# A change to a kernel

A Trainium2 kernel in raw Bass. Each change is traced through the code before it is run; then its result is given, and at the end why.

## The inputs

From the reference program:

~~~python
kernel_name = 'mk_xattn_ffn_d2_seqx_r4_003c7b'
~~~

The reference program's inputs, by name, type and shape:

~~~text
x: float32 [16, 112, 256]
ctx_512: float32 [16, 375, 128]
L0_xattn_Wq: float32 [256, 256]
L0_xattn_Wkv: float32 [512, 128]
L0_xattn_Wo: float32 [256, 256]
L0_ffn_router_w: float32 [8, 256]
L0_ffn_w1: float32 [8, 512, 256]
L0_ffn_b1: float32 [8, 512]
L0_ffn_w2: float32 [8, 256, 512]
L0_ffn_b2: float32 [8, 256]
L1_xattn_ln1_g: float32 [256]
L1_xattn_ln1_b: float32 [256]
L1_xattn_ln2_g: float32 [256]
L1_xattn_ln2_b: float32 [256]
L1_xattn_a1_wq: float32 [16, 256, 32]
L1_xattn_a1_wk: float32 [16, 256, 32]
L1_xattn_a1_wv: float32 [16, 256, 32]
L1_xattn_a1_li1_w: float32 [512, 256]
L1_xattn_a1_li1_b: float32 [256]
L1_xattn_a1_lnx_g: float32 [256]
L1_xattn_a1_lnx_b: float32 [256]
L1_xattn_a1_lny_g: float32 [256]
L1_xattn_a1_lny_b: float32 [256]
L1_xattn_a1_ln3_g: float32 [256]
L1_xattn_a1_ln3_b: float32 [256]
L1_xattn_a1_li2_w: float32 [256, 1024]
L1_xattn_a1_li2_b: float32 [1024]
L1_xattn_a1_li3_w: float32 [1024, 256]
L1_xattn_a1_li3_b: float32 [256]
L1_xattn_a2_wq: float32 [16, 256, 32]
L1_xattn_a2_wk: float32 [16, 128, 32]
L1_xattn_a2_wv: float32 [16, 128, 32]
L1_xattn_a2_li1_w: float32 [512, 256]
L1_xattn_a2_li1_b: float32 [256]
L1_xattn_a2_lnx_g: float32 [256]
L1_xattn_a2_lnx_b: float32 [256]
L1_xattn_a2_lny_g: float32 [128]
L1_xattn_a2_lny_b: float32 [128]
L1_xattn_a2_ln3_g: float32 [256]
L1_xattn_a2_ln3_b: float32 [256]
L1_xattn_a2_li2_w: float32 [256, 1024]
L1_xattn_a2_li2_b: float32 [1024]
L1_xattn_a2_li3_w: float32 [1024, 256]
L1_xattn_a2_li3_b: float32 [256]
L1_ffn_Wg: float32 [256, 8]
L1_ffn_w1: float32 [256, 1024]
L1_ffn_w2: float32 [1024, 256]
~~~

## The kernel

This version passes the check below. Parts that the changes do not touch are left out, as marked.

~~~python
from contextlib import ExitStack
import numpy as np
import concourse.bass as bass
from concourse import mybir
from concourse.alu_op_type import AluOpType as ALU
F32 = mybir.dt.float32
U32 = mybir.dt.uint32
ACT = mybir.ActivationFunctionType
AX = mybir.AxisListType
P = 128
B, S, C = 16, 112, 256
L, D = 375, 128
# ... lines 13 to 15 left out
H = 16
EPS = 1e-5
class Counter:
    def __init__(self, nc, name, per=1, step=1, items=B, follows=None):
        self.sem = follows.sem if follows else nc.alloc_semaphore(name)
        self.base = follows.base + follows.items * follows.per * follows.step if follows else 0
        self.per, self.step, self.items = per, step, items
    def __call__(self, item, k=None):
        return self.sem, self.value(item, k)
    def due(self, item, k=None):
        value = self.value(item, k)
        return not isinstance(value, int) or value > self.base
    def value(self, item, k=None):
        return item * (self.per * self.step) + (self.base + (self.per if k is None else k) * self.step)
def pipelined(eng, body, items, ahead=0, behind=0, peel=0):
    first, last = behind + 1, items - max(ahead, peel)
    if last - first < 2:
        first = last = items
    for it in range(-ahead, first):
        body(it)
    if last > first:
        with eng.Fori(first, last) as it:
            body(it)
    for it in range(last, items + behind):
        body(it)
def has(item, items=B):
# ... lines 42 to 47 stand in the diff
    def before(self, index, item):
        it = item - self.jobs[index][0]
        for back in range(1, 2 * len(self.jobs) + 1):
            wrap, at = divmod(index - back, len(self.jobs))
            distance, counter, k = self.jobs[at]
            other = it + distance if wrap == 0 else it + (wrap + distance)
            if has(other, self.items):
                return counter, other, k
        return None
def constants():
    p = np.arange(P)
    parts = dict(
        ident=np.eye(P), ones=np.ones((P, P)),
        mask0=(p[:, None] // 16 % 2 == np.arange(2)[None, :]) * (16.0 ** -0.5),
        mask1=(p[:, None] // 32 == np.arange(4)[None, :]) * (32.0 ** -0.5),
        before=(p[:, None] < p[None, :]) * 1.0,
        after=(p[:, None] > p[None, :S]) * 1.0,
        powm=np.full((P, 1), -0.5), eps=np.full((P, 1), EPS),
        iota=np.tile(np.arange(40.0), (P, 1)),
        down=np.tile(E - np.arange(float(E)), (P, 1)),
        region=np.tile(float(ROOM) * np.arange(E), (P, 1)),
        steps=np.tile(float(P) * np.arange(B * S // P), (P, 1)))
# ... lines 70 to 82 left out
FB = F1 // P
GB = 4
GROUPS = B // GB
GS = GB * S
CONST_AT, CONST = constants()
COLS = [("a1_lnx_g", 2), ("a1_lnx_b", 2), ("a1_lny_g", 2), ("a1_lny_b", 2), ("a1_ln3_g", 2), ("a1_ln3_b", 2),
        ("a1_li2_b", 8), ("a2_lnx_g", 2), ("a2_lnx_b", 2), ("a2_lny_g", 1), ("a2_lny_b", 1), ("a2_ln3_g", 2),
        ("a2_ln3_b", 2), ("a2_li2_b", 8)]
# ... lines 91 to 104 left out
def program(nc, t, out):
    te, ve, ae, ge, se = nc.tensor, nc.vector, nc.scalar, nc.gpsimd, nc.sync
    with ExitStack() as ctx:
# ... lines 108 to 123 left out
        sums = sb("sums", [S, B * H])
        rsum = sb("rsum", [S, H])
        nmax = sb("nmax", [S, H])
# ... lines 127 to 138 left out
        class Ring:
            def __init__(self, **jobs):
                assert len(jobs) % 3 == 0
                self.at = {name: n for n, name in enumerate(jobs)}
                self.turns = [Turns(B, list(jobs.values())[i::3]) for i in range(3)]
            def bank(self, name):
                return psum[:, 4 + self.at[name] % 3, :]
            def place(self, name, b):
                n = self.at[name]
                last = self.turns[n % 3].before(n // 3, b)
                if last:
                    te.wait_ge(*last[0](*last[1:]))
# ... lines 151 to 158 left out
        def pool_gate():
            ge.tensor_tensor(junk2[:, word("gpsimd")], k["eps"][0:1, :], k["eps"][0:1, :], ALU.add)
        class Norm:
            def __init__(self, tag, rows_=S, blocks=1, follows=None):
                self.rows, self.blocks = rows_, blocks
                self.buf = sb(tag + "_stat", [rows_, blocks * 10])
                b = self.buf
                self.sixes = b[:, 0:6 * blocks].rearrange("p (n s) -> p n s", n=blocks)
                self.mv = b[:, 6 * blocks:8 * blocks].rearrange("p (n s) -> p n s", n=blocks)
                self.veps, self.rstd = b[:, 8 * blocks:9 * blocks], b[:, 9 * blocks:10 * blocks]
                c = lambda name, per=1: Counter(nc, tag + "_" + name, per,
                                                follows=follows and follows.counters[name])
                self.counters = dict(bn=c("bn"), mv=c("mv"), rs=c("rs", 2), xh=c("xh"))
                self.c_bn, self.c_mv, self.c_rs, self.c_xh = self.counters.values()
# ... lines 173 to 188 left out
            def power(self, b):
                r, n = self.rows, self.blocks
                ge.wait_ge(*self.c_mv(b))
                ge.tensor_tensor(self.veps, self.mv[:, :, 1], k["eps"][0:r, :].broadcast_to([r, n]),
                                 ALU.add).then_inc(self.c_rs.sem, 1)
# ... lines 194 to 213 left out
        class Cross:
            def __init__(self, tag, dh, wq, wk, wv, by_act, ctx_step=16, follows=None):
                self.BY_ACT, self.dh, self.wq, self.wk, self.wv = by_act, dh, wq, wk, wv
                self.ways = 32 // dh
                self.chunks = n = H * dh // P
                (self.Q, self.KT, self.Vx, self.PT, self.xh, self.xT, self.OT, self.ctxT, self.cx, self.cxh,
                 self.Rs) = carve(
                    work, (P, 4, S), (P, n, L), (LK, 2000), (LK, 2, 12, S), (S, C), (P, CB, S), (P, n, S),
                    (P, L), (LK, NK, D), (LK, NK, D), (P, 512))
                self.V = self.Vx[:, 0:4 * NK * P].rearrange("p (c n m) -> p c n m", c=4, n=NK)
                (self.Pr,) = carve(wa1[:, 3072:6072], (S, 8, L))
                self.RT = self.Rs[:, 0:n * S].rearrange("p (c s) -> p c s", c=n)
                self.counters = {}
                def c(name, per=1, step=1):
                    old = follows.counters[name] if follows and name in follows.counters else None
                    self.counters[name] = Counter(nc, tag + "_" + name, per, step, follows=old)
                    return self.counters[name]
                self.c = c
                self.ctx = c("ctx", 1, ctx_step)
                self.xt, self.xtv, self.qp, self.q = c("xt"), c("xtv"), c("qp", 2), c("q", 2)
                self.kp, self.kt, self.vp, self.v = (c(x, n) for x in ("kp", "kt", "vp", "v"))
                self.s, self.mx, self.e = c("s", 8), c("mx", 8), c("e", H)
                self.tr, self.pv = c("tr", 12), c("pv", 4)
                self.ptv, self.pta = c("ptv", 12 - len(self.BY_ACT)), c("pta", len(self.BY_ACT))
                self.rcp, self.sp, self.ro, self.rv, self.on = c("rcp"), c("sp"), c("ro"), c("rv"), c("on")
# ... lines 239 to 261 left out
            def numerators(self, b, p):
# ... lines 263 to 265 left out
                for i in range(2):
                    r = 2 * (p % 2) + i
                    ae.activation(self.Pr[:, 2 * (p % 4) + i, :], psS[0:S, r, 0:L], ACT.Exp,
                                  bias=nmax[:, 2 * p + i:2 * p + i + 1],
                                  accum_out=sums[:, bass.ds(b * H + self.head(p // 2, r), 1)]).then_inc(self.e.sem, 1)
# ... lines 271 to 333 left out
            def reciprocals(self, b):
# ... lines 335 to 337 left out
                ve.reciprocal(rsum[:, :], sums[:, bass.ds(b * H, H)]).then_inc(self.rcp.sem, 1)
            def spread_reciprocals(self, b):
# ... lines 340 to 343 left out
                ge.tensor_copy(self.Rs[0:S, 0:H * self.dh].rearrange("p (h d) -> p h d", h=H),
                               rsum[:, :].unsqueeze(2).broadcast_to([S, H, self.dh])).then_inc(self.sp.sem, 1)
# ... lines 346 to 392 left out
        def add_residual0(b, bank):
            ve.wait_ge(*wo_p(b))
            ve.tensor_tensor(X[:, b, :], bank[0:S, 0:C], X[:, b, :], ALU.add).then_inc(res0.sem, 1)
# ... lines 396 to 425 left out
        def pick(b, which):
# ... lines 427 to 429 left out
            m, src = ((m_1, lg), (m_2, lg_2))[which]
            n = 5 * which
            if which == 0:
# ... lines 433 to 436 left out
            step(n + 2, ve.scalar_tensor_tensor(cand0, src, m, k["down"][0:S, :], ALU.is_equal, ALU.mult))
            step(n + 3, ve.tensor_reduce(cm0, cand0, AX.X, ALU.max))
            step(n + 4, ve.tensor_tensor(both[:, which, :], cand0, cm0.broadcast_to([S, E]), ALU.is_equal))
            if which == 0:
                step(n + 5, ve.scalar_tensor_tensor(lg_2, both[:, 0, :], -3.0e38, lg, ALU.mult, ALU.add))
            else:
                step(n + 5, ve.tensor_tensor(chosen, both[:, 0, :], both[:, 1, :], ALU.add))
# ... lines 444 to 448 left out
        def assign_slots(b, bank):
# ... lines 450 to 453 left out
            step(1, ve.tensor_tensor(pos0, bank[0:S, 0:E], next_slot, ALU.add))
            step(2, ve.tensor_tensor(next_slot, bank[0:S, E:2 * E], next_slot, ALU.add))
            step(3, ve.tensor_tensor(prod0, both, pos0.unsqueeze(1).broadcast_to([S, TOP, E]), ALU.mult))
            step(4, ve.tensor_reduce(posk0, prod0, AX.X, ALU.add))
# ... lines 458 to 484 left out
        def a0_tensor(it):
            if is_first(it + 1):
# ... lines 487 to 543 left out
        def a0_vector(it):
            for g in range(4):
# ... lines 546 to 548 left out
                if g == 0 and has(it + 1):
                    if is_first(it + 1):
                        ve.wait_ge(*s_x(0))
                    if is_first(it):
# ... lines 553 to 605 left out
        def a0_sync(it):
# ... lines 607 to 610 left out
            if is_first(it + 1):
# ... lines 612 to 617 left out
        class Chain:
            def __init__(self, tag, eng):
                self.c, self.n, self.eng = Counter(nc, tag), 0, eng
# ... lines 621 to 635 left out
        def top_two(step):
            iota8 = k["iota"][0:S, 0:E].unsqueeze(1).broadcast_to([S, B, E])
            src = LG[:, :, :]
            for m, oh in ((m1, oh1), (m2, oh2)):
                step(ve.tensor_reduce(m, src, AX.X, ALU.max))
                step(ve.tensor_tensor(eq, src, over_e(m), ALU.is_equal))
                step(ve.scalar_tensor_tensor(cand, eq, -100.0, iota8, ALU.mult, ALU.add))
                step(ve.tensor_reduce(cm, cand, AX.X, ALU.min))
                step(ve.tensor_tensor(oh, cand, over_e(cm), ALU.is_equal))
                if oh is oh1:
                    step(ve.scalar_tensor_tensor(lg2, oh1, -3.0e38, LG[:, :, :], ALU.mult, ALU.add))
                    src = lg2
        def route_vector():
# ... lines 649 to 658 left out
            step(ve.tensor_reduce(nt, over, AX.X, ALU.add))
            step(ve.tensor_tensor_scan(ntc, k["ones"][0:S, 0:E], nt, 0.0, ALU.mult, ALU.add))
            step(ve.tensor_tensor(past, k["iota"][0:1, :].unsqueeze(2).broadcast_to([1, 40, E]),
                                  ntc[0:1, :].unsqueeze(1).broadcast_to([1, 40, E]), ALU.is_ge))
            step(ve.tensor_reduce(eidf, past, AX.X, ALU.add))
            step(ve.tensor_tensor(past_nt, past, nt[0:1, :].unsqueeze(1).broadcast_to([1, 40, E]), ALU.mult))
            step(ve.tensor_reduce(done_, past_nt, AX.X, ALU.add))
            step(ve.tensor_tensor(row, k["iota"][0:1, :], done_, ALU.subtract))
            step(ve.tensor_scalar(row, row, float(P), None, ALU.mult))
            step(ve.scalar_tensor_tensor(row, eidf, float(ROOM), row, ALU.mult, ALU.add))
# ... lines 669 to 674 left out
            step(ve.scalar_tensor_tensor(gap, start, -float(P), k["region"][0:S, :], ALU.mult, ALU.add))
# ... lines 676 to 679 left out
            step(ve.tensor_reduce(off, in_gap, AX.X, ALU.add))
# ... lines 681 to 683 left out
            step(ve.tensor_scalar(p12[:, 0, :], p12[:, 1, :], 1.0, None, ALU.add))
# ... lines 685 to 695 left out
        XA, XO, hT, hid, wq2, wk2, wv2, a2_li1, a2_li2, a2_li3, f1w, f2w = carve(
            arena, (S, B, C), (S, B, C), (P, CB, B * S), (P, FB, GS), (P, CB, 512), (P, 1, 512), (P, 1, 512),
            (P, 4, C), (P, CB, F1), (P, FB, C), (P, CB, F1), (P, FB, C))
        wq1, wk1, wv1, a1_li1, a1_li2, a1_li3 = carve(
            wa1, (P, CB, 512), (P, CB, 512), (P, CB, 512), (P, 4, C), (P, CB, F1), (P, FB, C))
# ... lines 701 to 712 left out
        def m_load(j, r, it):
            at = tile_row(j)
            if isinstance(j, int) and j == 0:
# ... lines 716 to 734 left out
        def m_weights(j, r, it):
            e = expert(ve, j)
            if isinstance(j, int) and j == 0:
# ... lines 738 to 751 left out
        def m_gelu(j, r, it):
# ... lines 753 to 756 left out
            for fb in range(F0 // P):
                ins = ae.activation(hT_[:, r, fb, :], psH[:, r, fb * P:(fb + 1) * P], ACT.Gelu,
                                    bias=b1e[:, e, fb:fb + 1])
# ... lines 760 to 769 left out
        def m_bias_down(j, r, it):
# ... lines 771 to 774 left out
            ve.tensor_tensor(yg[:, r, :], psY[:, 0:C], b2e[:, e, :], ALU.add).then_inc(m_yg.sem, 1)
# ... lines 776 to 788 left out
        def moe_sync(it):
            if is_first(it):
# ... lines 791 to 827 left out
        def gather(b):
            if isinstance(b, int) and b == 0:
# ... lines 830 to 841 left out
        def combine(b):
            for n in range(TOP):
# ... lines 844 to 847 left out
                ve.scalar_tensor_tensor(X[:, b, :], yk[:, n, :], p12[:, n, bass.ds(b, 1)], X[:, b, :],
                                        ALU.mult, ALU.add).then_inc(c_cmb.sem, 1)
        HB = 512 // P
        XH = lambda cb: slice(cb * P, (cb + 1) * P)
        class Residual:
            def __init__(self, tag, norm, xb, scaled, ln, pre):
                self.norm, self.xb, self.ln, self.pre = norm, xb, ln, pre
                self.xs = scaled
                self.xa, self.fin = Counter(nc, tag + "_xa", 3), Counter(nc, tag + "_fin", 3 if pre == "a2" else 2)
            def affine(self, b):
                if is_first(b):
# ... lines 859 to 863 left out
                ge.tensor_tensor(XA[:, b, :], self.xs, rows[self.ln + "_b"], ALU.add).then_inc(self.xa.sem, 1)
                ge.wait_ge(*self.xa(b, 2))
                pool_gate()
                ge.tensor_tensor(XO[:, b, :], XA[:, b, :], rows[self.pre + "_li1_b"], ALU.add).then_inc(self.xa.sem, 1)
            def finish(self, b, norm3):
                ge.wait_ge(*norm3.c_xh(b))
                pool_gate()
                ge.tensor_tensor(XO[:, b, :], XO[:, b, :], XA[:, b, :], ALU.add).then_inc(self.fin.sem, 1)
                ge.wait_ge(*self.fin(b, 1))
                pool_gate()
                ge.tensor_tensor(XO[:, b, :], XO[:, b, :], rows[self.pre + "_li3_b"], ALU.add).then_inc(self.fin.sem, 1)
                if self.pre == "a2":
                    ge.wait_ge(*self.fin(b, 2))
                    pool_gate()
                    ge.tensor_tensor(XO[:, b, :], XO[:, b, :], X[:, b, :], ALU.add).then_inc(self.fin.sem, 1)
        def affine_copy(dst, src, g, b_, cb):
            return ae.activation(dst, src, ACT.Identity, bias=b_[:, cb:cb + 1], scale=g[:, cb:cb + 1])
# ... lines 881 to 883 left out
        nA, nB, nC, nD = Norm("nA", follows=n0), Norm("nB", follows=nr), Norm("nC"), Norm("nD")
# ... lines 885 to 901 left out
        def u_exp(b, g):
# ... lines 903 to 905 left out
            for i in range(4):
                h = 4 * g + i
                ins = ae.activation(Pr1[:, g % 2, i * S:(i + 1) * S], psS[0:S, g % 2, i * S:(i + 1) * S], ACT.Exp,
                                    bias=nmax[:, h:h + 1], accum_out=sums[:, bass.ds(b * H + h, 1)])
# ... lines 910 to 923 left out
                             k["after"][0:S, :].unsqueeze(1).broadcast_to([S, 4, S]), ALU.mult).then_inc(u_pt.sem, 1)
# ... lines 925 to 935 left out
        def u_recip(b):
# ... lines 937 to 939 left out
            ve.reciprocal(rsum[:, :], sums[:, bass.ds(b * H, H)]).then_inc(u_rcp.sem, 1)
        def u_divide(b):
# ... lines 942 to 945 left out
            ve.tensor_tensor(On1.rearrange("p (h d) -> p h d", h=H), psO[0:S, :].rearrange("p (h d) -> p h d", h=H),
                             rsum[:, :].unsqueeze(2).broadcast_to([S, H, 32]), ALU.mult).then_inc(u_on.sem, 1)
# ... lines 948 to 996 left out
        def add_out(li, res, counter):
            def action(b, bank=psM):
                ve.wait_ge(*li(b))
                ve.wait_ge(*res.xa(b))
                ve.tensor_tensor(XO[:, b, :], bank[0:S, 0:C], XO[:, b, :], ALU.add).then_inc(counter.sem, 1)
# ... lines 1002 to 1023 left out
        def bank_free1(bank, n, b):
            last = turns1[bank].before(n, b)
            if last:
                te.wait_ge(*last[0](*last[1:]))
# ... lines 1028 to 1114 left out
                if g == 3 and has(it - 1):
                    ve.wait_ge(*u_xo(it - 1))
                    nD.statistics(it - 1, XO[:, it - 1, :])
                if g == 3 and has(it + 2):
                    ve.wait_ge(*r1.xa(it + 2, 2))
                    nC.statistics(it + 2, XA[:, it + 2, :])
                if g == 3 and has(it - 1):
                    if u_ht.due(it - 2):
                        ve.wait_ge(*u_ht(it - 2))
                    nD.apply(it - 1, XO[:, it - 1, :], xh3)
        def a1_gpsimd(it):
            if has(it + 2):
                nA.power(it + 2)
            if has(it + 3):
                gather(it + 3)
            if has(it + 2):
                nB.power(it + 2)
                r1.affine(it + 2)
            if has(it - 1):
                nD.power(it - 1)
            if has(it + 2):
                nC.power(it + 2)
# ... lines 1137 to 1143 stand in the diff
                    (("h", FB, B // GB), ("gl", FB, B // GB), ("y", GB, B // GB), ("done", 1, B)), old)]
                self.h, self.gl, self.y, self.done = self.counters
            def up(self, g, f):
                if f == 0:
                    if self.ready.due(g * GB + GB - 1):
                        te.wait_ge(*self.ready(g * GB + GB - 1))
                if self.gl.due(g, f + 1 - 4):
                    te.wait_ge(*self.gl(g, f + 1 - 4))
                for cb in range(CB):
                    ins = te.matmul(psS[:, f % 4, 0:GS], self.w1[:, cb, XH(f)], hT[:, cb, bass.ds(g * GS, GS)],
                                    start=cb == 0, stop=cb == CB - 1)
                ins.then_inc(self.h.sem, 1)
            def act(self, g, f):
                ae.wait_ge(*self.h(g, f + 1))
                if f == 0:
                    if self.y.due(g - 1):
                        ae.wait_ge(*self.y(g - 1))
                if self.bias is None:
                    ins = ae.activation(hid[:, f, :], psS[:, f % 4, 0:GS], self.func)
                else:
                    ins = ae.activation(hid[:, f, :], psS[:, f % 4, 0:GS], self.func, bias=self.bias[:, f:f + 1])
                ins.then_inc(self.gl.sem, 1)
            def down(self, g, q):
                if q == 0:
                    te.wait_ge(*self.gl(g))
                if self.done.due(g * GB + q - 2):
                    te.wait_ge(*self.done(g * GB + q - 2))
                for f in range(FB):
                    ins = te.matmul(psT[0:S, q % 2, 0:C], hid[:, f, q * S:(q + 1) * S], self.w2[:, f, :],
                                    start=f == 0, stop=f == FB - 1)
                ins.then_inc(self.y.sem, 1)
            def add(self, g, q):
                ve.wait_ge(*self.y(g, q + 1))
# ... lines 1177 to 1190 stand in the diff
            return ve.tensor_tensor(XO[:, b, :], y, XO[:, b, :], ALU.add)
        f_1 = FeedForward("f1", a1_li2, k["a1_li2_b"], a1_li3, ACT.Gelu, u_htv, add_f1)
        x2 = Cross("a2", 32, wq2, wk2, wv2, [2, 5, 8, 11], ctx_step=1, follows=x0)
        nE, nF, nG = (Norm(n, follows=old) for n, old in (("nE", nA), ("nF", nB), ("nG", nC)))
        nX = Norm("nX", LK, NK, follows=nD)
        xb2, xh4, xs2 = carve(wa1, (S, C), (S, C), (S, C))
        r2 = Residual("r2", nE, xb2, xs2, "ln2", "a2")
        s_cx = Counter(nc, "cx", 1, 16)
        v_li, v_xo, v_ht, v_htv, v_ct = (Counter(nc, "a2_" + n, follows=old) for n, old in (
            ("li", u_li), ("xo", u_xo), ("ht", u_ht), ("htv", u_htv), ("ct", u_xt)))
        def transpose_rows2(b, bank):
            te.wait_ge(*nF.c_xh(b))
            transpose_blocks(x2.xh, CB, S, bank).then_inc(x2.xt.sem, 1)
        def copy_rows2(b, bank):
            ae.wait_ge(*x2.xt(b))
            for cb in range(CB):
                ins = affine_copy(x2.xT[:, cb, :], bank[:, cb * S:(cb + 1) * S], k["a2_lnx_g"], k["a2_lnx_b"], cb)
            ins.then_inc(x2.xtv.sem, 1)
        def copy_queries2(b, half, bank):
            ve.wait_ge(*x2.qp(b, half + 1))
            if x2.s.due(b - 1, 4 * (half + 1)):
                ve.wait_ge(*x2.s(b - 1, 4 * (half + 1)))
# ... lines 1213 to 1227 left out
        ring2 = Ring(t9=(-1, *x2.third(9)), q1=(0, x2.q, 2), t10=(-1, *x2.third(10)), v1=(0, x2.v, 2),
                     t11=(-1, *x2.third(11)), r=(-1, x2.rv, 1), k2=(0, x2.kt, 3), h=(-2, v_htv, 1),
# ... lines 1230 to 1237 left out
        transpose_h2, copy_h2 = transpose_h(nG, xh4, v_ht), copy_h(v_ht, "a2", v_htv)
        def rows2_statistics(b):
            if isinstance(b, int):
                ve.wait_ge(*f_1.done(b))
            nE.statistics(b, XO[:, b, :])
        def ctx_statistics(b):
            ve.wait_ge(*s_cx(b))
            nX.statistics(b, x2.cx)
        def rows2_apply(b):
            if r2.xa.due(b - 1, 1):
                ve.wait_ge(*r2.xa(b - 1, 1))
            nE.apply(b, XO[:, b, :], xb2)
        def rows2_again(b):
            ve.wait_ge(*r2.xa(b, 2))
            nF.statistics(b, XA[:, b, :])
        def queries2_apply(b):
            if x2.xt.due(b - 1):
                ve.wait_ge(*x2.xt(b - 1))
            nF.apply(b, XA[:, b, :], x2.xh)
        def ctx_apply(b):
            if v_ct.due(b - 1):
                ve.wait_ge(*v_ct(b - 1))
# ... lines 1260 to 1265 stand in the diff
                te.wait_ge(*f_1.done(B - 1))
            for g in range(4):
                bt, gt = quads_back(it, g, 1)
                bv, gv = quads_back(it, g, 2)
                if has(it):
                    x2.scores(it, 2 * g)
# ... lines 1272 to 1277 stand in the diff
                    x2.queries(it, 1, ring2.place("q1", it))
                if g == 1 and has(it):
# ... lines 1280 to 1285 stand in the diff
                    transpose_third(x2, ring2, bt, 3 * gt + 1)
                if g == 0 and has(it):
                    x2.values(it, 1, ring2.place("v1", it))
                if g == 1 and has(it):
                    x2.values(it, 3, ring2.place("v3", it))
                if g == 2 and has(it + 1):
                    transpose_rows2(it + 1, ring2.place("x", it + 1))
                if g == 3 and has(it + 1):
# ... lines 1294 to 1299 stand in the diff
                    x2.keys(it, 2, ring2.place("k2", it))
                if g == 0 and has(it - 2):
                    transpose_h2(it - 2, ring2.place("h", it - 2))
                if g == 1 and has(it):
                    x2.keys(it, 3, ring2.place("k3", it))
                if g == 1 and has(it + 1):
                    transpose_ctx(it + 1, ring2.place("ctx", it + 1))
                if g == 2 and has(it + 1):
                    x2.keys(it + 1, 0, ring2.place("k0", it + 1))
                if g == 3 and has(it + 1):
                    x2.keys(it + 1, 1, ring2.place("k1", it + 1))
# ... lines 1311 to 1326 stand in the diff
                    copy_ctx(it + 1, ring2.bank("ctx"))
                if g == 3 and has(it + 1):
                    copy_rows2(it + 1, ring2.bank("x"))
                    x2.copy_keys(it + 1, 0, ring2.bank("k0"))
                if has(it):
                    x2.numerators(it, 2 * g)
                    x2.numerators(it, 2 * g + 1)
        def a2_vector(it):
            for g in range(4):
                bt, gt = quads_back(it, g, 1)
                if g == 0 and has(it - 1):
                    x2.reciprocals(it - 1)
                if g == 2 and later(it + 1):
                    queries2_apply(it + 1)
                if has(it):
                    x2.row_max(it, 2 * g)
                    x2.row_max(it, 2 * g + 1)
                if has(bt):
                    copy_third(x2, ring2, bt, 3 * gt)
                if g == 0 and has(it):
                    copy_queries2(it, 1, ring2.bank("q1"))
                if g == 1 and has(it):
# ... lines 1349 to 1390 left out
        def a2_sync(it):
            if has(it + 1):
                if is_first(it + 1):
                    se.wait_ge(*f_1.y(0, 1))
# ... lines 1395 to 1397 left out
        def last_group(g):
            return isinstance(g, int) and g == GROUPS - 1
        def f1_tensor(g):
            for f in range(FB):
                f_1.tensor_up(g, f)
            for q in range(GB):
                if has(g, GROUPS):
                    f_1.down(g, q)
        def f1_scalar(g):
            for f in range(FB):
                f_1.scalar_act(g, f)
            f_1.scalar_ahead(g)
        def f1_vector(g):
            if last_group(g):
                rows2_statistics(0)
                ctx_statistics(0)
                rows2_apply(0)
                rows2_again(0)
                queries2_apply(0)
                ctx_apply(0)
            for q in range(GB):
                if has(g, GROUPS):
                    f_1.add(g, q)
        def f1_gpsimd(g):
            if last_group(g):
                nE.power(0)
                nX.power(0)
                r2.affine(0)
                nF.power(0)
# ... lines 1427 to 1433 stand in the diff
        def transpose_g(b):
            te.wait_ge(*nH.c_xh(b))
            if g_tv.due(b - 1):
                te.wait_ge(*g_tv(b - 1))
            transpose_blocks(xr, CB, S).then_inc(g_t.sem, 1)
        def copy_g_static(b):
            ve.wait_ge(*g_t(b))
            ve.wait_ge(*g_ta(b))
            if g_l.due(b - 1):
                ve.wait_ge(*g_l(b - 1))
            ve.tensor_copy(xTr, psum_rows(CB, S)).then_inc(g_tv.sem, 1)
        def copy_g(b):
            ae.wait_ge(*g_t(b))
            ae.activation(hT[:, :, bass.ds(b * S, S)], psum_rows(CB, S), ACT.Copy).then_inc(g_ta.sem, 1)
        def logits_g(b):
            te.wait_ge(*g_tv(b))
            if g_lv.due(b - 1):
                te.wait_ge(*g_lv(b - 1))
            for cb in range(CB):
                ins = te.matmul(psO[0:S, 0:E], xTr[:, cb, :], wg[:, cb, :], start=cb == 0, stop=cb == CB - 1)
            ins.then_inc(g_l.sem, 1)
        def copy_logits_g(b):
            ve.wait_ge(*g_l(b))
            ve.tensor_copy(LG[:, b, :], psO[0:S, 0:E]).then_inc(g_lv.sem, 1)
        def router_statistics(b):
            ve.wait_ge(*f_2.done(b))
            nH.statistics(b, X[:, b, :])
        def router_apply(b):
            if g_t.due(b - 1):
# ... lines 1463 to 1492 stand in the diff
                    if f == 2 * q + 1 and has(g - 1, GROUPS):
# ... lines 1494 to 1501 stand in the diff
                    nH.power((g - 1) * GB + q)
        gate_w = sb("gate_w", [S, B])
        c_gd, c_ge = Counter(nc, "gd"), Counter(nc, "ge")
        gchain = Chain("gating", ve)
        g_e, = carve(work[:, 8000:9000], (S, B, E))
        g_den, g_1, g_2 = carve(work[:, 9000:10000], *[(S, B)] * 3)
        def gating_vector():
            def step(ins):
                gchain(ins)
                gchain.settle()
            if g_lv.due(B - 1):
                ve.wait_ge(*g_lv(B - 1))
            top_two(step)
            ve.tensor_tensor(g_e, LG[:, :, :], over_e(m1), ALU.subtract).then_inc(c_gd.sem, 1)
            ve.wait_ge(c_ge.sem, 1)
            step(ve.tensor_reduce(g_den, g_e, AX.X, ALU.add))
            step(ve.reciprocal(g_den, g_den))
            step(ve.tensor_tensor(g_e, g_e, over_e(g_den), ALU.mult))
            for oh, dst in ((oh1, g_1), (oh2, g_2)):
                step(ve.tensor_tensor(prod, oh, g_e, ALU.mult))
                step(ve.tensor_reduce(dst, prod, AX.X, ALU.add))
            step(ve.tensor_tensor(g_den, g_1, g_2, ALU.add))
            step(ve.tensor_scalar(g_den, g_den, float(np.finfo(np.float32).eps), None, ALU.max))
            step(ve.reciprocal(g_den, g_den))
            step(ve.tensor_tensor(g_1, g_1, g_den, ALU.mult))
            step(ve.tensor_tensor(g_2, g_2, g_den, ALU.mult))
            step(ve.tensor_tensor(gate_w[:, :], g_1, g_2, ALU.add))
        def gating_scalar():
            ae.wait_ge(c_gd.sem, 1)
# ... lines 1531 to 1537 stand in the diff
                    b = g * GB + q
                    se.wait_ge(*f_3.done(b))
                    se.dma_start(out[b, :, :], X[:, b, :]).then_inc(s_out.sem, 16)
        def f3_tensor(g):
            for f in range(FB):
                f_3.tensor_up(g, f)
            for q in range(GB):
                if has(g, GROUPS):
                    f_3.down(g, q)
        def f3_scalar(g):
            for f in range(FB):
                if f == 4 and is_first(g):
                    gating_scalar()
                f_3.scalar_act(g, f)
            f_3.scalar_ahead(g)
        def f3_vector(g):
            for q in range(GB):
                if has(g, GROUPS):
                    f_3.add(g, q)
        with nc.Block() as block:
            @block.sync
            def _(eng):
                dma = lambda dst, src, c_: eng.dma_start(dst, src).then_inc(c_.sem, 16)
# ... lines 1561 to 1569 left out
                pipelined(eng, a0_sync, B, ahead=1)
# ... lines 1571 to 1580 left out
                pipelined(eng, moe_sync, TILES // R, ahead=1, behind=1)
                eng.wait_ge(*c_cmb(B - 1))
                for n, dst in (("a2_wq", wq2), ("a2_wk", wk2), ("a2_wv", wv2), ("a2_li1", a2_li1), ("a2_li2", a2_li2),
                               ("a2_li3", a2_li3), ("f1", f1w), ("f2", f2w), ("wg", wg[:, :, :])):
                    dma(dst, blocks(t[n]), s_wa2)
                pipelined(eng, a2_sync, B, ahead=1)
                pipelined(eng, f3_sync, GROUPS)
                eng.wait_ge(*s_out(0))
            @block.tensor
            def _(eng):
                eng.wait_ge(*s_const(0))
                pipelined(eng, a0_tensor, B, ahead=1, behind=2)
                eng.wait_ge(c_idx.sem, 1)
                pipelined(eng, moe_tensor, TILES // R, ahead=1, behind=1)
                eng.wait_ge(*s_wa1(0))
                pipelined(eng, a1_tensor, B, ahead=1, behind=2)
                pipelined(eng, f1_tensor, GROUPS, ahead=1, peel=1)
                pipelined(eng, a2_tensor, B, ahead=1, behind=2)
                pipelined(eng, f2_tensor, GROUPS, ahead=1, behind=1)
                pipelined(eng, f3_tensor, GROUPS, ahead=1)
            @block.scalar
            def _(eng):
                eng.wait_ge(*s_const(0))
                pipelined(eng, a0_scalar, B, ahead=1, behind=2)
                zero_tails(eng, range(1, E, 2))
                route_scalar()
                pipelined(eng, moe_scalar, TILES // R, ahead=1)
                pipelined(eng, a1_scalar, B, ahead=1, behind=2)
                pipelined(eng, f1_scalar, GROUPS, ahead=1, peel=1)
                pipelined(eng, a2_scalar, B, ahead=1, behind=2)
                pipelined(eng, f2_scalar, GROUPS, ahead=1, behind=1)
                pipelined(eng, f3_scalar, GROUPS, ahead=1)
            @block.vector
            def _(eng):
                ve.memset(zeros, 0.0).then_inc(c_zero.sem, 1)
                ve.memset(x0.V, 0.0).then_inc(c_vz.sem, 1)
                eng.wait_ge(*s_const(0))
                ve.tensor_copy(next_slot, k["region"][0:S, :]).then_inc(c_zero.sem, 1)
                ve.wait_ge(c_zero.sem, 2)
                ve.wait_ge(c_vz.sem, 1)
                pipelined(eng, a0_vector, B, ahead=1, behind=2)
                route_vector()
                pipelined(eng, moe_vector, TILES // R, ahead=1, behind=1)
# ... lines 1624 to 1630 stand in the diff
            def _(eng):
                eng.wait_ge(*s_const(0))
                pipelined(eng, a0_gpsimd, B, ahead=1, behind=2)
                pipelined(eng, a1_gpsimd, B, ahead=3, behind=1)
                pipelined(eng, f1_gpsimd, GROUPS, peel=1)
                pipelined(eng, a2_gpsimd, B, ahead=1, behind=1, peel=2)
                pipelined(eng, f2_gpsimd, GROUPS, behind=1)
def layout(i):
    a = {n: np.asarray(v) for n, v in i.items()}
    T = lambda x, *axes: np.ascontiguousarray(np.transpose(x, axes) if axes else x.T)
    g = {n[9:]: v for n, v in a.items() if n.startswith("L1_xattn_")}
    cols = np.concatenate([T(g[n].reshape(w, P)) for n, w in COLS], 1)
    heads = lambda w: T(w, 1, 0, 2).reshape(w.shape[1], H * w.shape[2])
    d = dict(x=a["x"], const=CONST, cols=cols, rows=np.stack([g[n] for n in ROWS]),
             ctx=a["ctx_512"], ctxT=T(a["ctx_512"], 0, 2, 1),
             wq0=T(a["L0_xattn_Wq"]), wkv0=T(a["L0_xattn_Wkv"]), wo0=T(a["L0_xattn_Wo"]),
             rw=T(a["L0_ffn_router_w"]), w1e=T(a["L0_ffn_w1"], 0, 2, 1), w2e=T(a["L0_ffn_w2"], 0, 2, 1),
             b1e=T(a["L0_ffn_b1"].reshape(E, F0 // P, P), 2, 0, 1), b2e=a["L0_ffn_b2"],
             wg=a["L1_ffn_Wg"], f1=a["L1_ffn_w1"], f2=a["L1_ffn_w2"])
    for p in ("a1", "a2"):
        for n in ("wq", "wk", "wv"):
            d[f"{p}_{n}"] = heads(g[f"{p}_{n}"])
# ... lines 1653 to 1667 left out
~~~

## The check

Each version is built for the chip and then run in the instruction-level simulator with its race detector on. The run must end, and the outputs must be finite and agree with the reference within bounds. A version can fail by a data race, a semaphore race, a deadlock, NaN or inf, wrong values, a read of memory that it has not written, or a refusal by the build. The simulator fills memory that was never written with NaN and refuses most reads of bytes that still belong to an earlier tile.

## Change 1, to the kernel above

~~~diff
--- before.py
+++ after.py
@@ -42,6 +42,8 @@
     return not isinstance(item, int) or 0 <= item < items
 def is_first(item):
     return isinstance(item, int) and item == 0
+def is_item(item, which):
+    return isinstance(item, int) and item == which
 class Turns:
     def __init__(self, items, jobs):
         self.items, self.jobs = items, jobs
@@ -1137,7 +1139,8 @@
             if has(it - 1):
                 r1.finish(it - 1, nD)
         class FeedForward:
-            def __init__(self, tag, w1, bias, w2, func, ready, add, follows=None):
+            def __init__(self, tag, w1, bias, w2, func, ready, add, follows=None, early=0):
+                self.early = early
                 self.w1, self.bias, self.w2, self.func, self.ready, self.post = w1, bias, w2, func, ready, add
                 old = follows.counters if follows else [None] * 4
                 self.counters = [Counter(nc, f"{tag}_{name}", per, 1, items, o) for (name, per, items), o in zip(
@@ -1177,14 +1180,14 @@
                 self.post(g * GB + q, psT[0:S, q % 2, 0:C]).then_inc(self.done.sem, 1)
             def tensor_up(self, g, f):
                 d, f = (0, f + 2) if f + 2 < FB else (1, f + 2 - FB)
-                if has(g + d, GROUPS):
+                if has(g + d, GROUPS) and not (is_first(g + d) and f < self.early):
                     self.up(g + d, f)
             def scalar_act(self, g, f):
-                if f + 2 < FB and has(g, GROUPS):
+                if f + 2 < FB and has(g, GROUPS) and not (is_first(g) and f + 2 < self.early):
                     self.act(g, f + 2)
             def scalar_ahead(self, g):
                 for f in range(2):
-                    if has(g + 1, GROUPS):
+                    if has(g + 1, GROUPS) and not (is_first(g + 1) and f < self.early):
                         self.act(g + 1, f)
         def add_f1(b, y):
             ve.wait_ge(*r1.fin(b))
@@ -1260,6 +1263,14 @@
             nX.apply(b, x2.cx, x2.cxh)
         def later(b):
             return has(b) and not is_first(b)
+        def early_up2(it, which, f):
+            if is_item(it, which):
+                if f < 4:
+                    te.wait_ge(*x2.e(B - 1, H - 3 + f))
+                f_2.up(0, f)
+        def early_act2(it, which, f):
+            if is_item(it, which):
+                f_2.act(0, f)
         def a2_tensor(it):
             if is_first(it + 1):
                 te.wait_ge(*s_wa2(0))
@@ -1272,6 +1283,10 @@
                     x2.scores(it, 2 * g + 1)
                 if has(bv):
                     x2.weigh_values(bv, gv)
+                if g == 0:
+                    early_up2(it, B, 0)
+                if g == 1:
+                    early_up2(it, B, 2)
                 if has(bt):
                     transpose_third(x2, ring2, bt, 3 * gt)
                 if g == 0 and has(it):
@@ -1280,6 +1295,9 @@
                     x2.values(it, 2, ring2.place("v2", it))
                 if g == 2 and has(it - 1):
                     li2(it - 1, ring2.place("out", it - 1))
+                if g == 2:
+                    early_up2(it, B, 3)
+                    early_up2(it, B, 4)
                 if g == 3 and has(it + 1):
                     x2.values(it + 1, 0, ring2.place("v0", it + 1))
                 if has(bt):
@@ -1294,6 +1312,8 @@
                     x2.queries(it + 1, 0, ring2.place("q0", it + 1))
                 if has(bt):
                     transpose_third(x2, ring2, bt, 3 * gt + 2)
+                if g == 0:
+                    early_up2(it, B, 1)
                 if g == 0 and has(it - 1):
                     x2.transpose_reciprocals(it - 1, ring2.place("r", it - 1))
                 if g == 0 and has(it):
@@ -1311,16 +1331,25 @@
         def a2_scalar(it):
             for g in range(4):
                 bl, gl_ = quads_back(it, g, 2)
+                if g == 1:
+                    early_act2(it, B, 0)
                 if has(bl):
                     copy_third(x2, ring2, bl, 3 * gl_ + 2)
                 if g == 0 and has(it):
                     x2.copy_keys(it, 1, ring2.bank("k1"))
                 if g == 1 and has(it - 1):
                     x2.copy_reciprocals(it - 1, ring2.bank("r"))
+                if g == 1:
+                    early_act2(it, B, 1)
                 if g == 1 and has(it):
                     x2.copy_keys(it, 2, ring2.bank("k2"))
+                if g == 1:
+                    early_act2(it, B + 1, 4)
                 if g == 1 and has(it - 2):
                     copy_h2(it - 2, ring2.bank("h"))
+                if g == 1:
+                    early_act2(it, B, 2)
+                    early_act2(it, B, 3)
                 if g == 2 and has(it):
                     x2.copy_keys(it, 3, ring2.bank("k3"))
                 if g == 2 and has(it + 1):
@@ -1427,7 +1456,7 @@
         def add_f2(b, y):
             ve.wait_ge(*r2.fin(b))
             return ve.tensor_tensor(X[:, b, :], y, XO[:, b, :], ALU.add)
-        f_2 = FeedForward("f2", a2_li2, k["a2_li2_b"], a2_li3, ACT.Gelu, v_htv, add_f2, f_1)
+        f_2 = FeedForward("f2", a2_li2, k["a2_li2_b"], a2_li3, ACT.Gelu, v_htv, add_f2, f_1, early=5)
         nH = Norm("nH", follows=nE)
         g_t, g_tv, g_ta, g_l, g_lv = (Counter(nc, "g_" + n, follows=old) for n, old in (
             ("t", rt), ("tv", rtv), ("ta", u_rcp), ("l", rl), ("lv", rlv)))
@@ -1463,30 +1492,69 @@
                 ve.wait_ge(*g_t(b - 1))
             nH.apply(b, X[:, b, :], xr)
         def f2_tensor(g):
-            for f in range(FB + GB):
-                if f >= FB and has(g, GROUPS):
-                    f_2.down(g, f - FB)
+            if is_item(g, GROUPS):
+                f_3.up(0, 0)
+                transpose_g(B - 1)
+                logits_g(B - 2)
+                f_3.up(0, 1)
+                logits_g(B - 1)
+                f_3.up(0, 2)
+                return
+            for f in range(FB):
                 for q in range(GB):
                     if f == 2 * q + 2 and has(g - 1, GROUPS):
                         transpose_g((g - 1) * GB + q)
                     if f == 2 * q + 4 and has(g - 1, GROUPS):
                         logits_g((g - 1) * GB + q)
-                if f < FB:
-                    f_2.tensor_up(g, f)
+                f_2.tensor_up(g, f)
+            last = is_item(g, GROUPS - 1)
+            for q in range(GB):
+                if has(g, GROUPS):
+                    f_2.down(g, q)
+                if q == 0 and has(g - 1, GROUPS):
+                    transpose_g(g * GB - 1)
+                    logits_g(g * GB - 2)
+                if q == 2 and has(g - 1, GROUPS):
+                    logits_g(g * GB - 1)
+                if last and q > 0:
+                    transpose_g(g * GB + q - 1)
+                if last and q > 1:
+                    logits_g(g * GB + q - 2)
         def f2_scalar(g):
+            if is_item(g, GROUPS):
+                f_3.act(0, 0)
+                copy_g(B - 1)
+                f_3.act(0, 1)
+                f_3.act(0, 2)
+                return
             for f in range(FB):
                 for q in range(GB):
                     if f == 2 * q + 2 and has(g - 1, GROUPS):
                         copy_g((g - 1) * GB + q)
                 f_2.scalar_act(g, f)
-            for q in range(GB):
-                if FB == 2 * q + 2 and has(g - 1, GROUPS):
-                    copy_g((g - 1) * GB + q)
+            if has(g - 1, GROUPS):
+                copy_g(g * GB - 1)
             f_2.scalar_ahead(g)
+            if is_item(g, GROUPS - 1):
+                for q in range(GB - 1):
+                    copy_g(g * GB + q)
         def f2_vector(g):
+            if is_item(g, GROUPS):
+                router_apply(B - 1)
+                copy_g_static(B - 2)
+                copy_logits_g(B - 3)
+                copy_g_static(B - 1)
+                copy_logits_g(B - 2)
+                copy_logits_g(B - 1)
+                return
+            last = is_item(g, GROUPS - 1)
             for f in range(FB + GB):
                 if f >= FB and has(g, GROUPS):
                     f_2.add(g, f - FB)
+                    if last and f > FB:
+                        router_apply(g * GB + f - FB - 1)
+                    if last:
+                        router_statistics(g * GB + f - FB)
                 for q in range(GB):
                     if f == 2 * q and has(g - 1, GROUPS):
                         router_statistics((g - 1) * GB + q)
@@ -1494,8 +1562,12 @@
                         router_apply((g - 1) * GB + q)
                     if f == 2 * q + 3 and has(g - 1, GROUPS):
                         copy_g_static((g - 1) * GB + q)
-                    if f == 2 * q + 5 and has(g - 1, GROUPS):
+                    if f == min(2 * q + 5, FB + 2) and has(g - 1, GROUPS):
                         copy_logits_g((g - 1) * GB + q)
+                if last and f > FB + 1:
+                    copy_g_static(g * GB + f - FB - 2)
+                if last and f > FB + 2:
+                    copy_logits_g(g * GB + f - FB - 3)
         def f2_gpsimd(g):
             for q in range(GB):
                 if has(g - 1, GROUPS):
@@ -1531,7 +1603,7 @@
             ae.activation(g_e, g_e, ACT.Exp).then_inc(c_ge.sem, 1)
         def add_f3(b, y):
             return ve.scalar_tensor_tensor(X[:, b, :], y, gate_w[:, bass.ds(b, 1)], X[:, b, :], ALU.mult, ALU.add)
-        f_3 = FeedForward("f3", f1w, None, f2w, ACT.Relu, g_ta, add_f3, f_2)
+        f_3 = FeedForward("f3", f1w, None, f2w, ACT.Relu, g_ta, add_f3, f_2, early=3)
         def f3_sync(g):
             for q in range(GB):
                 if has(g, GROUPS):
@@ -1624,7 +1696,7 @@
                 pipelined(eng, a1_vector, B, ahead=2, behind=1)
                 pipelined(eng, f1_vector, GROUPS, peel=1)
                 pipelined(eng, a2_vector, B, ahead=1, behind=1, peel=2)
-                pipelined(eng, f2_vector, GROUPS, behind=1)
+                pipelined(eng, f2_vector, GROUPS, behind=1, peel=1)
                 gating_vector()
                 pipelined(eng, f3_vector, GROUPS)
             @block.gpsimd
~~~

### Trace

Step 1, the hunks in order.
- `is_item`: an int-only test, no buffer touched.
- `FeedForward(early=)`: `tensor_up`, `scalar_act` and `scalar_ahead` skip group 0 blocks with f < early.
- `early_up2`, `early_act2`: move `f_2.up(0, 0..4)` (psS banks 0 to 3, sem h) and `f_2.act(0, 0..4)` (hid, sem gl) into phase a2.
- `a2_tensor`: ups at it = 16. `a2_scalar`: acts 0 to 3 at it = 16, act 4 at it = 17.
- `f_2` gets early=5, `f_3` gets early=3.
- `f2_tensor`, `f2_scalar`, `f2_vector`: router work of the last group moves into g = 3; g = 4 becomes a special branch that also runs `f_3.up/act(0, 0..2)`. They touch the transpose bank, psO, hT, xr, xTr and LG.
- `f2_vector` gets peel=1.

Step 2, which trips are ints. `a2_tensor` has ahead=1, behind=2: first=3, last=15, so Fori(3,15) and then ints 15, 16, 17; B and B+1 are reached as ints. `a2_scalar` must use the same range, and does. `f2_tensor` and `f2_scalar`: first=2, last=3, difference 1, so all trips are ints -1..4. `f2_vector` without peel would give last=4 and Fori(2,4), hiding g = 3; with peel=1 last=3 and all trips 0..4 are ints. `f2_gpsimd` keeps Fori(2,4), but its body is only `nH.power((g - 1) * GB + q)`, and g = 4 follows as an int, giving 12..15.

Step 3, each block exactly once, in order. F1 // P is 8 (`a2_li2_b` has 8 columns). Ups of f_2 in a2: g=0 places 0, then 1; g=1 places 2; g=2 places 3 and 4. f2_tensor(-1) offers (0,0) and (0,1), both skipped; g=0 offers 2..7 and skips 2, 3, 4, then issues (1,0), (1,1). Acts: 0, 1, 2, 3 at it=16; 4 at it=17, whose call stands between the others in the text but fires one trip later. `scalar_ahead(-1)` skips 0 and 1; `scalar_act(0, f)` emits 5, 6, 7. For f_3: up and act 0, 1, 2 at g=4; the later loops skip f<3 and start at 3. The h and gl counts stay in block order.

Step 4, does an early up overwrite scores not yet read? `te.wait_ge(*x2.e(B - 1, H - 3 + f))` gives counts 13, 14, 15, 16. In `numerators`, r = 2*(p%2)+i: p=6 reads banks 0 and 1 as counts 13 and 14, p=7 reads banks 2 and 3 as 15 and 16. Block f writes bank f, so each wait names exactly that bank's last ScalarE reader. VectorE's `row_max` reads come before, since the Exp takes its bias from nmax; the wait lines inside numerators are left out. `scores` needs has(it), false at 16. Block 4 has no e wait, but `gl(0, 1)` is base+1 and due, so bank 0 waits for act 0.

Step 5, inputs of the early ups. f=0 waits `self.ready(3)`, the v_htv of item 3, copied long before it=16. Weights: `te.wait_ge(*s_wa2(0))` at the head of a2. For the output, `y.due(-1)` is false, so what frees hid? TensorE waited `f_1.done(B - 1)` before a2, and act waits h from a later up; f_1's downs are finished. The arena carve gives hid its own range beside XA, XO, hT and the weights, and x2's own buffers come from work and wa1.

Step 6, deadlock at it=16. TensorE: weigh_values(15, 2), up0, thirds 9, 10, 11, up1, transpose r, transpose h(14), then at g=1 weigh_values(15, 3) and up2, at g=2 li2(15), up3, up4. ScalarE: g=1 act0, copy third 11, copy r, act1, copy_h2(14), act2, act3. Ring slot h (index 7) shares a bank with t11 (index 4); its wait needs ScalarE's copy of third 11, behind act0 only, whose up0 was issued first. Act1 needs up1, issued before r. Act2 needs up2, after `weigh_values(15, 3)`, which needs copies already made. Act3 needs up3 behind li2(15), which needs the reciprocal copy made before act1 and VectorE work. Up4 needs act0. No cycle appears; at it=17 act4 finds up4 issued.

Step 7, the last group's router order. TensorE g=3: transposes 8, 9, 10 and logits 8, 9 in the f loop; down0, T11, L10; down1, T12; down2, L11, T13, L12; down3, T14, L13. g=4: up0, T15, L14, up1, L15, up2. VectorE g=3, from f=7: logits copy 9, static 10, apply 11; f=8: add 12, stats 12; f=9: add 13, apply 12, stats 13, logits copy 10, static 11; f=10: add 14, apply 13, stats 14, logits copy 11 (min gives 10), static 12; f=11: add 15, apply 14, stats 15, static 13, logits copy 12. g=4: apply 15, static 14, logits copy 13, static 15, logits copies 14, 15. All series are gap-free.

Step 8, can these block each other? T12 needs xh(12) and tv(11). VectorE's f=9 waits on y of down1 (issued), g_t(11) (issued), g_l(10) (issued) and g_ta(11), which ScalarE makes after its acts. T13 needs tv(12): f=10 waits y of down2, g_l(11), g_t(12), all issued earlier. Down3 needs done(13), from f=9. T14 needs xh(14) and tv(13) from f=11, which wait on down3's y, T13 and L12. T15 needs tv(14), after T14, L13 and copy_g(14), which ScalarE has in g=3. L15 needs tv(15), which needs L14 and copy_g(15), placed after act(0,0). It closes.

Step 9, data under the moved router work. copy_g(b) overwrites hT while ups of group 3 might read it? T(b) follows `f_2.done(b)`, past all ups of that group. The transpose bank has two readers; `copy_g_static` waits `g_ta(b)`, so tv(b-1) frees it from both. Single xr: apply waits g_t(b-1). Statistics b+1 always follow apply b, as before.

Step 10, f_3 early. up(0,0..2) on banks 0..2: down(3,0) waited `self.gl(g)`, so every f_2 act had read. hid is still an operand of down(3,3); act waits h of a later matmul, and the Trainium skill's TensorE page states that MATMULs start and complete in program order. `g_ta(3)` guards hT of group 0. GELU and ReLU acts precede `gating_scalar` at f==4, which awaits only VectorE's c_gd; VectorE reaches it unaided by f_3.

Step 11, weighing. No fault was found. The riskiest new access is the write of psS in the a2 tail, closed by `te.wait_ge(*x2.e(B - 1, H - 3 + f))`; next is the ring order at it=16, partly in unprinted lines. The forecast is that the version passes.

Verdict before the run: it passes the check (chance of passing: 88 in 100).

### Result

The version passed the check. It also gave the right result on a Trainium2 chip.

## Why change 1 passed

A near version deadlocked:

~~~text
DeadlockException: Deadlock detected!
simulate(): machine quiescent with 18 timeline(s) still parked — deadlock:
  core 0 I-12631: parked on SemWait { wait: SyncWait { sync_type: semaphore, id: 133, ant_name: Some("n0_mv"), wait_mode: sem_ge_imm, wait_value: Some(61), wait_reg: None }, receive_overhead_ns: 35 }
  core 0 I-13221: parked on SemWait { wait: SyncWait { sync_type: semaphore, id: 211, ant_name: Some("f1_y"), wait_mode: sem_ge_reg, wait_value: None, wait_reg: Some("DVE_tmp_11561") }, receive_overhead_ns: 11 }
[cut]
~~~

From that version to this one:

~~~diff
--- before.py
+++ after.py
@@ -1552,4 +1552,6 @@
                 if f >= FB and has(g, GROUPS):
                     f_2.add(g, f - FB)
+                    if last and f > FB:
+                        router_apply(g * GB + f - FB - 1)
                     if last:
                         router_statistics(g * GB + f - FB)
@@ -1561,8 +1563,6 @@
                     if f == 2 * q + 3 and has(g - 1, GROUPS):
                         copy_g_static((g - 1) * GB + q)
-                    if f == 2 * q + 5 and has(g - 1, GROUPS):
+                    if f == min(2 * q + 5, FB + 2) and has(g - 1, GROUPS):
                         copy_logits_g((g - 1) * GB + q)
-                if last and f > FB:
-                    router_apply(g * GB + f - FB - 1)
                 if last and f > FB + 1:
                     copy_g_static(g * GB + f - FB - 2)
@@ -1697,5 +1697,5 @@
                 pipelined(eng, f1_vector, GROUPS, peel=1)
                 pipelined(eng, a2_vector, B, ahead=1, behind=1, peel=2)
-                pipelined(eng, f2_vector, GROUPS, behind=1)
+                pipelined(eng, f2_vector, GROUPS, behind=1, peel=1)
                 gating_vector()
                 pipelined(eng, f3_vector, GROUPS)
~~~

The easiest place to break is the last trip of `f2_vector`. The code rule is that `is_item` is true only for a Python int, so `if last:` vanishes inside a Fori. With `behind=1` alone, `first` is 2 and `last` is 4, so g = 3 runs in the loop. `peel=1` makes `last` 3, and every trip is an int.

The near version lacked that. Its loop issued no `router_statistics` for items 12 to 15. nH follows nE, nA and n0, so its base on `n0_mv` is 48 and item 12 needs 48 + 13 = 61, the immediate value parked on; that is likely `nH.power` of item 12. TensorE, unrolled, issues down(3,1) and then `transpose_g` for item 12, whose `nH.c_xh` never comes. Down(3,2) therefore never issues, and VectorE likely parks in `f_2.add` for it. The `f1_y` wait through `DVE_tmp_11561` fits a loop trip.

A second cycle, not run alone, is prevented by `min(2 * q + 5, FB + 2)`. Logits of item 12 wait for `g_lv` of item 11 and stand before down(3,3). At f = 11 the copy of item 11 would follow the add that needs down(3,3); at f = 10 it comes first.

The trace in hindsight. The forecast was right. Step 2 decided it: it worked out that without the peel the range becomes Fori(2,4), "hiding g = 3", which is the near version's fault.

Step 10 is false where it says "VectorE reaches it unaided by f_3". `copy_g_static(B - 1)` waits for `copy_g(B - 1)`, queued behind `f_3.act(0, 0)`, and `logits_g(B - 1)` stands behind `f_3.up(0, 1)`. Both early blocks precede `gating_scalar`, so no cycle forms.

Step 7 placed the copy of item 11 at f = 10, but step 8 never named the wait of logits 12 on it. Step 6 rested partly on left-out lines (`quads_back`, `li2`); the passing run settles that doubt for the simulator, and the chip gave the right result.

To carry over. When work is added under an int-only test such as `is_item`, compute for each engine's `pipelined` call whether that trip is unrolled. When next-item work is put between the last matmul groups, check that each VectorE copy it waits for comes before the add of a later group.
